# A change to a kernel

A Trainium2 kernel in Tile for eight cores. Each change is traced through the code before it is run; then its result is given, and at the end why.

## The inputs

From the reference program:

~~~python
kernel_name = 'mk_xattn_seq_d1_seqx_r2_d3dc25'
_drawn_inputs = setup_float32
def setup_float32(seed: int=0):
    np.random.seed(seed)
    _w = jnp.asarray
    def _rec_inputs():
        import jax
        import jax.numpy as jnp
        _rk = jax.random.key(0)
        x = -0.0003929 + 0.9999 * jax.random.normal(jax.random.fold_in(_rk, 1), (8, 512, 1024), jnp.float32)
        _lenS = 512 - jax.random.randint(jax.random.fold_in(_rk, 7), (8,), 0, max(1, 512 // 4) + 1, jnp.int32)
        _lenS2 = 512 - jax.random.randint(jax.random.fold_in(_rk, 8), (8,), 0, max(1, 512 // 4) + 1, jnp.int32)
        _ctx_2048P = jax.random.normal(jax.random.fold_in(_rk, 11), (8, 16, 1024), jnp.float32)
        _ctx_2048c = jax.random.dirichlet(jax.random.fold_in(_rk, 511), 0.3 * jnp.ones((16,), jnp.float32), (8, 512))
        _ctx_2048t = jnp.einsum('bsk,bkd->bsd', _ctx_2048c, _ctx_2048P)
        _ctx_2048t = _ctx_2048t * jax.lax.rsqrt(jnp.mean(jnp.square(_ctx_2048t)) + 1e-12) * 0.953939
        ctx_2048 = 2.81802e-05 + 1.00001 * (_ctx_2048t + 0.3 * jax.random.normal(jax.random.fold_in(_rk, 611), (8, 512, 1024), jnp.float32))
        return (x, ctx_2048)
    x, ctx_2048 = _rec_inputs()
    def _L0_xattn_setup():
        import jax, jax.numpy as jnp
        import numpy as np
        B, C1, C2, N = (8, 512, 512, 1024)
        D = C2 // 8
        key = jax.random.key(0)
        ks = jax.random.split(key, 8)
        s1 = 1.0 / np.sqrt(C1)
        s2 = 1.0 / np.sqrt(C2)
        return {'x1': jax.random.normal(ks[0], (B, C1, N), jnp.float32), 'x2': jax.random.normal(ks[1], (B, C2, N), jnp.float32), 'Wq': jax.random.uniform(ks[2], (D, C1), jnp.float32, -s1, s1), 'bq': jax.random.uniform(ks[3], (D,), jnp.float32, -s1, s1), 'Wk': jax.random.uniform(ks[4], (D, C2), jnp.float32, -s2, s2), 'bk': jax.random.uniform(ks[5], (D,), jnp.float32, -s2, s2), 'Wv': jax.random.uniform(ks[6], (C1, C2), jnp.float32, -s2, s2), 'bv': jax.random.uniform(ks[7], (C1,), jnp.float32, -s2, s2)}
    _L0_xattn_all = _L0_xattn_setup()
    _L0_xattn_in = {k: v for k, v in _L0_xattn_all.items() if k in ('Wq', 'bq', 'Wk', 'bk', 'Wv', 'bv')}
    del _L0_xattn_all
    return {'x': x, 'ctx_2048': ctx_2048, 'L0_xattn_Wq': _L0_xattn_in['Wq'], 'L0_xattn_bq': _L0_xattn_in['bq'], 'L0_xattn_Wk': _L0_xattn_in['Wk'], 'L0_xattn_bk': _L0_xattn_in['bk'], 'L0_xattn_Wv': _L0_xattn_in['Wv'], 'L0_xattn_bv': _L0_xattn_in['bv']}
def setup_float32(seed=0):
    import zlib
    import numpy as np
    out = dict(_drawn_inputs(seed))
    spreads = {}
    factors = {'L0_xattn_bq': 2.746, 'L0_xattn_bk': 8.0}
    for name, (base, spread) in spreads.items():
        noise = np.random.default_rng([zlib.crc32(name.encode()), seed]).standard_normal(out[name].shape)
        drawn = base * np.exp(spread * noise) if base else spread * noise
        out[name] = jnp.asarray(drawn.astype(out[name].dtype))
    for name, factor in factors.items():
        out[name] = (out[name] * factor).astype(out[name].dtype)
    return out
def setup_inputs():
    return {k: jnp.asarray(v).astype(jnp.bfloat16) for k, v in setup_float32(0).items()}
~~~

## The kernel

This version passes the check below.

~~~python
from concourse import bass, mybir
from concourse.libnrt import get_dma_mask_from_physical, logical_to_physical_core_id
from concourse.libnrt import PhysicalAddress
BF = mybir.dt.bfloat16
F32 = mybir.dt.float32
ACT = mybir.ActivationFunctionType
ALU = mybir.AluOpType
AX = mybir.AxisListType
ET = mybir.EngineType
B, C, M, N, D = 8, 512, 1024, 1024, 64
NT = N // 128
MT = M // 128
CT = C // 128
KT = C // 128
NB = 256
NNB = N // NB
JB = NB // 128
LOADS = "wv0 wv3 wv2 c0 c1 c2 c3 wkq x1 x2 x0 x3 wv1"
SCHEDULE = """
WT0 eWT0@A WT2 WT3 eWT2@A V010 eWT3@A V200 V000 V201 V001 V011 V002 V012 V013 V202 eV01@A V003
V203 eV00@D WKQ eV20@A V310 V311 eWKQ@D V312 BT V313 eBT@D Q2 eV31@D K0 eQ2@A K1 K2 eR5@A K3
eR4@A Q0 eKa@A Q1 eQ0@D WT1 eQ1@D eR1@A S4 eR0@D eWT1@A eR3@D S5 MX4 V300 eR2@A V100 V301 V110
MX5 V210 EX4 V302 V211 V303 V111 EX5 eV30@D V101 V102 V103 DG4 V112 eV10@A V113 DG5 V212 T4
eV11@D V213 eT4@A T5 eV21@D S2 eT5@A S3 MX2 AV210 AV230 MX3 AV211 EX2 AV231 eAV21@D AV220 EX3
DG2 AV221 eAV23@D AV200 eAV22@D T2 DG3 AV201 eT2@A T3 eAV20@D S0 eT3@A S1 MX0 Q3 AV120 eQ3@A
eR6@A AV121 MX1 EX0 AV110 AV111 eAV12@D EX1 AV100 eR7@D eAV11@D AV130 DG0 AV101 DG1 T0 eAV10@D
T1 eT0@D AV131 eT1@A S6 eAV13@D AV010 MX6 AV011 S7 eAV01@D AV000 EX6 MX7 AV001 AV020 eAV00@D EX7
AV021 DG6 AV030 eAV02@D T6 DG7 AV031 eT6@D T7 eAV03@D AV320 eT7@D AV330 AV331 AV321 eAV33@D
AV310 eAV32@D AV300 AV311 AV301 eAV31@D eAV30@D
"""
def input_shard_spec():
    dev = ("core_a", "core_b", "hbm")
    return {"x": (dev, None, None), "ctx_2048": (dev, None, None)}
def make_ident(nc, ident):
    nc.gpsimd.memset(ident, 1.0)
    nc.gpsimd.affine_select(
        out=ident,
        in_=ident,
        compare_op=ALU.is_equal,
        fill=0.0,
        base=0,
        pattern=[[-1, 128]],
        channel_multiplier=1,
    )
def chip_phys(arm, rank):
    logical = arm.logical - arm.logical % 8 + rank
    return PhysicalAddress.from_phys(
        logical_to_physical_core_id(logical, arm.node_id_4), node_id=arm.node_id_4
    )
def kernel(tc, ins, outs):
    nc = tc.nc
    out = outs[0]
    x, ctx = ins["x"], ins["ctx_2048"]
    wq, wk, wv = ins["L0_xattn_Wq"], ins["L0_xattn_Wk"], ins["L0_xattn_Wv"]
    bq, bk, bv = ins["L0_xattn_bq"], ins["L0_xattn_bk"], ins["L0_xattn_bv"]
    order = SCHEDULE.split()
    pieces = [(int(t[2]), int(t[3])) for t in order if t.startswith("AV") and t[4] == "1"]
    with (
        tc.sbuf_pool(name="sb", bufs=1) as sb,
        tc.psum_pool(name="ps_s", bufs=2) as ps_s,
        tc.psum_pool(name="ps_m", bufs=4) as ps_m,
    ):
        recv = sb.tile([128, len(pieces), 8, NB], BF, name="recv")
        xb = [sb.tile([128, KT, NB], BF, name=f"x{b}") for b in range(NNB)]
        cb = [sb.tile([128, M], BF, name=f"c{k}") for k in range(KT)]
        wkq_n = sb.tile([128, C], BF, name="wkq_n")
        wv_n = [sb.tile([128, C], BF, name=f"wv_n{c}") for c in range(CT)]
        wkqT = sb.tile([128, KT, 2, 64], BF, name="wkqT")
        wvT = [sb.tile([128, KT, 128], BF, name=f"wvT{c}") for c in range(CT)]
        b_n = sb.tile([CT + 2, 128], BF, name="b_n")
        bT = sb.tile([128, CT + 2], F32, name="bT")
        ident = sb.tile([128, 128], BF, name="ident")
        tiny = sb.tile([128, 1], F32, name="tiny")
        warm = sb.tile([128, 512], BF, name="warm")
        q_a = [sb.tile([128, 128], BF, name=f"qa{b}") for b in range(NNB)]
        q_b = [sb.tile([128, 128], BF, name=f"qb{b}") for b in range(NNB)]
        k_a = sb.tile([128, M // 2], BF, name="k_a")
        e_sb = [sb.tile([128, M], BF, name=f"e{j}") for j in range(NT)]
        en_sb = [sb.tile([128, M], BF, name=f"en{j}") for j in range(NT)]
        nmx = [sb.tile([128, 1], F32, name=f"nmx{j}") for j in range(NT)]
        ssum = [sb.tile([128, 1], F32, name=f"ssum{j}") for j in range(NT)]
        rinv = [sb.tile([128, 1], F32, name=f"rinv{j}") for j in range(NT)]
        aT = [sb.tile([128, MT, NB], BF, name=f"aT{b}") for b in range(NNB)]
        vT = [[sb.tile([128, 4, 128], BF, name=f"vT{c}_{p}") for p in range(2)] for c in range(CT)]
        ccm = tc.collective(
            replica_groups=[list(range(8))], sems=len(pieces), shared_outs=[recv[:]]
        )
        with ccm as cc:
            nc.vector.memset(warm[:], 0.0)
            loads = {"wkq": [(wkq_n[0:64, :], wk[:, :]), (wkq_n[64:128, :], wq[:, :])]}
            for b in range(4):
                loads[f"c{b}"] = [(cb[b][:], ctx[0, 128 * b : 128 * b + 128, :])]
                loads[f"x{b}"] = [(xb[b][:], x[0, :, NB * b : NB * b + NB].rearrange("(k p) m -> p k m", p=128))]
                loads[f"wv{b}"] = [(wv_n[b][:], wv[128 * b : 128 * b + 128, :])]
            for name in LOADS.split():
                for dst, src in loads[name]:
                    nc.sync.dma_start(out=dst, in_=src)
            make_ident(nc, ident[:])
            nc.gpsimd.dma_start(out=b_n[0:CT, :], in_=bv[:].rearrange("(t p) -> t p", p=128))
            for row, vec in ((CT, bk), (CT + 1, bq)):
                nc.gpsimd.dma_start(
                    out=b_n[row : row + 1, :].rearrange("o (h d) -> o h d", h=2),
                    in_=vec[:].rearrange("(o h d) -> o h d", o=1, h=1).to_broadcast([1, 2, 64]),
                )
            nc.scalar.activation(tiny[:], warm[:, 0:1], ACT.Exp)
            ps = {}
            stile = {}
            def bank(name, dt=F32):
                ps[name] = ps_m.tile([128, 2048 // (4 if dt == F32 else 2)], dt, name="bank", tag="bank")
                return ps[name]
            def copy(eng, dst, src):
                (nc.scalar.copy if eng == "A" else nc.vector.tensor_copy)(dst, src)
            def add_bias(eng, dst, src, bias):
                if eng == "A":
                    nc.scalar.activation(dst, src, ACT.Identity, bias=bias)
                else:
                    nc.vector.tensor_scalar(dst, src, bias, None, op0=ALU.add)
            def four(t):
                return t[:, 0:512].rearrange("p (a b) -> p a b", b=128)
            def WARM():
                pw = bank("warm")
                for _ in range(4):
                    nc.tensor.matmul(pw[:], warm[:, 0:128], warm[:], start=True, stop=True)
            def transposes(name, src, n):
                pt = bank(name, BF)
                for i in range(n):
                    nc.tensor.transpose(pt[:, 128 * i : 128 * i + 128], src[:, 128 * i : 128 * i + 128], ident[:])
            def WKQ():
                transposes("WKQ", wkq_n, KT)
            def eWKQ(eng):
                copy(eng, wkqT[:].rearrange("p a h b -> p a (h b)"), four(ps["WKQ"]))
            def WT(c):
                transposes(f"WT{c}", wv_n[c], KT)
            def eWT(eng, c):
                copy(eng, wvT[c][:], four(ps[f"WT{c}"]))
            def BT():
                pt = bank("BT", BF)
                nc.tensor.transpose(pt[:, 0 : CT + 2], b_n[:], ident[0 : CT + 2, 0 : CT + 2])
            def eBT(eng):
                copy(eng, bT[:], ps["BT"][:, 0 : CT + 2])
            def V(c, p, kt):
                key = f"V{c}{p}"
                pv = four(ps[key] if kt else bank(key))
                for i in range(4):
                    m = 512 * p + 128 * i
                    nc.tensor.matmul(
                        pv[:, i, :], cb[kt][:, m : m + 128], wvT[c][:, kt, :],
                        start=kt == 0 and i == 0, stop=kt == KT - 1 and i == 3,
                    )
            def eV(eng, c, p):
                copy(eng, vT[c][p][:], four(ps[f"V{c}{p}"]))
            def K(kt):
                pk = ps["K"] if kt else bank("K")
                for h in range(2):
                    nc.tensor.matmul(
                        pk[64 * h : 64 * h + 64, :], wkqT[:, kt, 0, :], cb[kt][:, 512 * h : 512 * h + 512],
                        start=kt == 0, stop=kt == KT - 1,
                    )
            def eKa(eng):
                add_bias(eng, k_a[:], ps["K"][:], bT[:, CT : CT + 1])
            def Q(b):
                pq = bank(f"Q{b}")
                for kt in range(KT):
                    for h in range(2):
                        nc.tensor.matmul(
                            pq[64 * h : 64 * h + 64, 0:128], wkqT[:, kt, 1, :], xb[b][:, kt, 128 * h : 128 * h + 128],
                            start=kt == 0, stop=kt == KT - 1,
                        )
            def eQ(eng, b):
                add_bias(eng, q_a[b][:], ps[f"Q{b}"][:, 0:128], bT[:, CT + 1 : CT + 2])
            def eR(eng, j):
                b, h = divmod(j, 2)
                r, o = slice(64 * h, 64 * h + 64), slice(64 - 64 * h, 128 - 64 * h)
                add_bias(eng, q_b[b][o, :], ps[f"Q{b}"][r, 0:128], bT[r, CT + 1 : CT + 2])
            def S(j):
                b, t = divmod(j, 2)
                stile[j] = ps_s.tile([128, M], F32, name="s", tag="s")
                for h in range(2):
                    r = slice(64 * h, 64 * h + 64)
                    nc.tensor.matmul(
                        stile[j][:, 512 * h : 512 * h + 512], (q_b if h != t else q_a)[b][r, :], k_a[r, :],
                        start=True, stop=True,
                    )
            def MX(j):
                nc.vector.tensor_reduce(nmx[j][:], stile[j][:], axis=AX.X, op=ALU.max, negate=True)
            def EX(j):
                nc.scalar.activation(e_sb[j][:], stile[j][:], ACT.Exp, bias=nmx[j][:], accum_out=ssum[j][:])
            def DG(j):
                nc.vector.reciprocal(rinv[j][:], ssum[j][:])
                nc.vector.tensor_scalar(en_sb[j][:], e_sb[j][:], rinv[j][:], None, op0=ALU.mult)
            def T(j):
                transposes(f"T{j}", en_sb[j], MT)
            def eT(eng, j):
                b, o = divmod(j * 128, NB)
                copy(eng, aT[b][:, :, o : o + 128], ps[f"T{j}"][:].rearrange("p (i n) -> p i n", n=128))
            def AV(b, ct, h):
                po = ps[f"AV{b}{ct}"] if h else bank(f"AV{b}{ct}")
                n = slice(128 * h, 128 * h + 128)
                for i in range(MT):
                    nc.tensor.matmul(
                        po[:, n], vT[ct][i // 4][:, i % 4, :], aT[b][:, i, n], start=i == 0, stop=i == MT - 1,
                    )
            def eAV(eng, b, ct):
                nc.vector.scalar_tensor_tensor(
                    recv[:, pieces.index((b, ct)), 0, :], ps[f"AV{b}{ct}"][:, 0:NB], bT[:, ct : ct + 1],
                    xb[b][:, ct, :], op0=ALU.add, op1=ALU.add,
                )
            stages = dict(
                WKQ=WKQ, eWKQ=eWKQ, BT=BT, eBT=eBT, WT=WT, eWT=eWT, V=V, eV=eV, K=K, eKa=eKa, Q=Q, eQ=eQ, eR=eR,
                S=S, MX=MX, EX=EX, DG=DG, T=T, eT=eT, AV=AV, eAV=eAV,
            )
            with tc.manual_schedule(engines={ET.PE, ET.Activation, ET.DVE}):
                WARM()
                for tok in order:
                    tok, _, eng = tok.partition("@")
                    name = tok.rstrip("0123456789")
                    args = [int(a) for a in tok[len(name) :]]
                    stages[name](*([eng] if eng else []), *args)
            for arm in tc.SwitchCoreId([ET.Pool, ET.SP], n=128):
                rank = arm.logical % 8
                p0 = chip_phys(arm, 0)
                if rank == 0:
                    cc.wait_entry_barrier(synchronizes=[])
                    inc = sum(
                        get_dma_mask_from_physical(chip_phys(arm, r).phys, p0.phys).bit_count()
                        for r in range(1, 8)
                    )
                    for p, (nb, ct) in enumerate(pieces):
                        cc.wait_inc(cc.sems[p], inc, acquire=[recv[:, p, 1:8]])
                        nc.sync.dma_start(
                            out=out[:, ct * 128 : ct * 128 + 128, nb * NB : nb * NB + NB].rearrange("r p n -> p r n"),
                            in_=recv[:, p],
                        )
                else:
                    mask = get_dma_mask_from_physical(arm.pa.phys, p0.phys)
                    for p in range(len(pieces)):
                        cc.remote_dma(
                            recv[:, p, rank], recv[:, p, 0],
                            remote_sem=cc.sems[p], pid=p0.pnc, routing_id=p0.rid, dma_engine_mask=mask,
                        )
~~~

## The check

Each version is built for the chip and then run in the instruction-level simulator with its race detector on. The run must end, and the outputs must be finite and agree with the reference within bounds. A version can fail by a data race, a semaphore race, a deadlock, NaN or inf, wrong values, a read of memory that it has not written, or a refusal by the build. The simulator fills memory that was never written with NaN and refuses most reads of bytes that still belong to an earlier tile. Tile gives a tile its slot at its first write; tiles of one tag take their slots in the order in which the code first writes them, while other ready work may be reordered; a deadlock over slots is found when the kernel is built.

## Change 1, to the kernel above

~~~diff
--- before.py
+++ after.py
@@ -76,7 +76,7 @@
         q_b = [sb.tile([128, 128], BF, name=f"qb{b}") for b in range(NNB)]
         k_a = sb.tile([128, M // 2], BF, name="k_a")
         e_sb = [sb.tile([128, M], BF, name=f"e{j}") for j in range(NT)]
-        en_sb = [sb.tile([128, M], BF, name=f"en{j}") for j in range(NT)]
+        diag = [sb.tile([128, 128], BF, name=f"diag{j}") for j in range(NT)]
         nmx = [sb.tile([128, 1], F32, name=f"nmx{j}") for j in range(NT)]
         ssum = [sb.tile([128, 1], F32, name=f"ssum{j}") for j in range(NT)]
         rinv = [sb.tile([128, 1], F32, name=f"rinv{j}") for j in range(NT)]
@@ -187,9 +187,14 @@
                 nc.scalar.activation(e_sb[j][:], stile[j][:], ACT.Exp, bias=nmx[j][:], accum_out=ssum[j][:])
             def DG(j):
                 nc.vector.reciprocal(rinv[j][:], ssum[j][:])
-                nc.vector.tensor_scalar(en_sb[j][:], e_sb[j][:], rinv[j][:], None, op0=ALU.mult)
+                nc.vector.tensor_scalar(diag[j][:], ident[:], rinv[j][:], None, op0=ALU.mult)
             def T(j):
-                transposes(f"T{j}", en_sb[j], MT)
+                pt = bank(f"T{j}", BF)
+                for i in range(MT):
+                    nc.tensor.matmul(
+                        pt[:, 128 * i : 128 * i + 128], e_sb[j][:, 128 * i : 128 * i + 128], diag[j][:],
+                        start=True, stop=True,
+                    )
             def eT(eng, j):
                 b, o = divmod(j * 128, NB)
                 copy(eng, aT[b][:, :, o : o + 128], ps[f"T{j}"][:].rearrange("p (i n) -> p i n", n=128))
~~~

### Trace

1. The diff, hunk by hunk. Hunk 1 removes `en_sb[j]` ([128, 1024] BF, eight tiles) and adds `diag[j]` ([128, 128] BF, eight tiles). Hunk 2, `DG`: the second DVE instruction now reads `ident` and `rinv[j]` and writes `diag[j]`. Hunk 2, `T`: `transposes(f"T{j}", en_sb[j], MT)` becomes `bank(f"T{j}", BF)` plus eight `nc.tensor.matmul` calls with stationary `e_sb[j]` blocks, moving `diag[j]`, output `pt` in PSUM, tag `bank`. No semaphore, pool or schedule token changes.

2. Space. `en_sb` took 8 × 2048 = 16384 bytes per partition; `diag` takes 8 × 256 = 2048. SBUF use falls. The PSUM tile is `2048 // 2` = 1024 bf16 columns, 2048 bytes, one bank, as before.

3. Leftover names. Is `en_sb` still read anywhere? Its uses were its declaration, `DG` and the argument in `T`; all three are gone. `diag` is declared before the functions that use it, and `transposes` is still used by `WKQ` and `WT`.

4. `DG` operands. `tensor_scalar(diag[j][:], ident[:], rinv[j][:], None, op0=ALU.mult)`: input [128, 128] BF in SBUF, scalar [128, 1] F32 in SBUF, output [128, 128] BF. All start at partition 0, so the shapes and engine are legal. `ident` is written by `make_ident(nc, ident[:])` on gpsimd before the manual schedule in code order. Tile tracks that write against the DVE read and places the wait. `rinv[j]` comes from the `reciprocal` one instruction earlier on DVE; Tile's dependency tracking covers that read as it did in the old line.

5. Order of producers for `T`. For j = 4 the schedule has `S4 ... MX4 ... EX4 ... DG4 ... T4 ... eT4@A`. `e_sb[4]` is written on ACT by `EX4`, `diag[4]` on DVE by `DG4`, and both are complete before PE reads them through tracked dependencies. For j = 0: `EX0 ... DG0 ... T0`; for j = 7: `EX7 ... DG7 ... T7`. `T` now also reads `e_sb[j]` from ACT directly, but `DG(j)` reads `ssum[j]`, from the same `EX`, so no cycle arises. Each `e_sb[j]` is written once, so no overwrite hazard arises.

6. The arithmetic. A matmul computes `lhsT.T @ rhs`. With lhsT = e block [n, m] and rhs = diag [n, n'], out[m, n'] = e[n', m] · rinv[n']. That is the normalized transpose wanted by `eT`, which reads `ps[f"T{j}"]` as `(i n)` with n = 128, giving block i at columns 128i. The reciprocal is now rounded to bf16 before the product, a relative error of at most about 2^-8 common to a row, small next to the other bf16 roundings. The zeros of `diag` times finite `e` values in [0, 1] give no NaN.

7. The matmul's flags. i = 0 writes columns 0:128 with `start=True, stop=True`; i = 3 writes 384:512; i = 7 writes 896:1024. Does each `start` damage earlier blocks? The Trainium skill's PSUM page says `first_mm` clears bits, not data, and no block is accumulated afterwards. Earlier blocks stay intact.

8. The output's dtype. `pt = bank(f"T{j}", BF)` makes `pt` a bf16 PSUM tile, and `nc.tensor.matmul(pt[:, 128 * i : 128 * i + 128], ...)` is an ordinary matmul. Is that output legal? The old code wrote the same bf16 tile through `nc.tensor.transpose`. The Trainium skill's PSUM page gives TensorE writes on trn2 as fp32 only, with transposes the exception because they write the input dtype uncast; a non-transpose matmul that writes bf16 belongs to a later chip. No line sets a transpose mode here. Every other matmul in the kernel (`WARM`, `V`, `K`, `Q`, `S`, `AV`) writes a bank from the default `dt=F32`. So all 64 new matmuls have an output the hardware rules do not allow.

9. Could the tile be fp32 after all? `bank` passes `dt` straight to `ps_m.tile`, so it is bf16. Eight fp32 blocks of 128 would need 4096 bytes, two banks, and `pt` has one. Nothing printed converts the dtype.

10. Weighing. Ordering, space, shapes and values all close. The remaining fault is the bf16 output of a plain matmul, present on every schedule and met first at `T4`, while the kernel is being built. The forecast is a refusal by the build. The residual doubt is that the exact builder check is not printed; if it let the dtype through, the values would be expected to agree.

Verdict before the run: the build refuses it (chance of passing: 14 in 100).

### Result

The version was refused by the build.

~~~text
AssertionError: matmul output must be fp32 out.dtype=bfloat16
~~~

## Why change 1 failed

Another version passed the same check. Against the failing version (the hunks that bear on the fault; 2 others are left out):

~~~diff
--- before.py
+++ after.py
@@ -187,14 +187,9 @@
                 nc.scalar.activation(e_sb[j][:], stile[j][:], ACT.Exp, bias=nmx[j][:], accum_out=ssum[j][:])
             def DG(j):
                 nc.vector.reciprocal(rinv[j][:], ssum[j][:])
-                nc.vector.tensor_scalar(diag[j][:], ident[:], rinv[j][:], None, op0=ALU.mult)
+                nc.vector.tensor_scalar(en_sb[j][:], e_sb[j][:], rinv[j][:], None, op0=ALU.mult)
             def T(j):
-                pt = bank(f"T{j}", BF)
-                for i in range(MT):
-                    nc.tensor.matmul(
-                        pt[:, 128 * i : 128 * i + 128], e_sb[j][:, 128 * i : 128 * i + 128], diag[j][:],
-                        start=True, stop=True,
-                    )
+                transposes(f"T{j}", en_sb[j], MT)
             def eT(eng, j):
                 b, o = divmod(j * 128, NB)
                 copy(eng, aT[b][:, :, o : o + 128], ps[f"T{j}"][:].rearrange("p (i n) -> p i n", n=128))
~~~

The message reports the first plain matmul whose output is not fp32. In `T`, `pt = bank(f"T{j}", BF)` passes `dt` to `ps_m.tile`, so `pt` is bfloat16. The call `nc.tensor.matmul(pt[:, 128 * i : 128 * i + 128], e_sb[j]..., diag[j][:], start=True, stop=True)` then writes it. The builder asserts `matmul output must be fp32 out.dtype=bfloat16`. The message does not name the instruction. It is likely the i = 0 block of `T4`, the first `T` token in `SCHEDULE`; all 64 new calls (8 tiles, 8 blocks each) share the fault.

The rule is in the message and in the Trainium skill's PSUM page: on trn2 TensorE writes fp32, except transposes, which write the input dtype uncast.

The passing kernel also writes a BF bank there, but through `nc.tensor.transpose` from the bf16 `en_sb[j]`, and that exception protected it. The repair restores `transposes(f"T{j}", en_sb[j], MT)` and the `DG` line that writes `en_sb[j]`, so it cures the fault by removing the plain matmul that wrote the BF bank.

On a chip. The build refuses this version, so no program exists and nothing reaches a chip.

The trace in hindsight. The forecast was right. Step 8 decided it: `bank(..., BF)` feeding a matmul that is not a transpose. Step 9 closed the escape by arithmetic: eight fp32 blocks of 128 columns take 8 × 128 × 4 = 4096 bytes against 2048 in `pt`. Step 8's count of 64 calls recounts as 8 × 8, and step 2's 16384 and 2048 bytes also hold. One detail of step 8 is false: `S` does not write a bank from the default `dt=F32`; it writes `stile[j]`, made by `ps_s.tile([128, M], F32, ...)`. That output is fp32 all the same, so the conclusion stands. The result settles the doubt left in step 10, whether the builder tests this dtype: it does. Step 10's remark that the values would agree if the dtype were let through was a guess, not run. The order of producers in step 5 was not run for this version either.

To carry over. When a PE transpose is replaced by a matmul against a scaled diagonal, check the dtype of the PSUM output tile: the bf16 bank that suited the transpose is refused for a plain matmul on trn2, and eight fp32 blocks of 128 columns no longer fit one bank.
